# A change to a kernel

A Trainium2 kernel in raw Bass. Each change is traced through the code before it is run; then its result is given, and at the end why.

## The inputs

From the reference program:

~~~python
kernel_name = 'mk_seq_postln_d1_jaxref_r8_72d564'
_drawn_inputs = setup_inputs
def setup_inputs(seed: int=0):
    np.random.seed(seed)
    _w = jnp.asarray
    def _L0_attn_setup():
        import jax, jax.numpy as jnp
        import numpy as np
        EMBED_DIM = 256
        NUM_HEADS = 16
        HEAD_DIM = EMBED_DIM // NUM_HEADS
        BASE = 10000.0
        def rotate_half(x):
            half = x.shape[-1] // 2
            x1, x2 = (x[..., :half], x[..., half:])
            return jnp.concatenate([-x2, x1], axis=-1)
        def apply_rope(x, base=BASE):
            S, Dh = (x.shape[-2], x.shape[-1])
            inv_freq = 1.0 / base ** (jnp.arange(0, Dh, 2, dtype=jnp.float32) / Dh)
            t = jnp.arange(S, dtype=jnp.float32)
            freqs = jnp.einsum('i,j->ij', t, inv_freq)
            emb = jnp.concatenate([freqs, freqs], axis=-1)
            return x * jnp.cos(emb) + rotate_half(x) * jnp.sin(emb)
        key = jax.random.key(seed)
        ks = jax.random.split(key, 9)
        B, S, D = (2, 256, EMBED_DIM)
        xavier = lambda k, shape: jax.random.uniform(k, shape, jnp.float32, -1.0, 1.0) * float(np.sqrt(6.0 / (shape[0] + shape[1])))
        return {'x': jax.random.normal(ks[0], (B, S, D), jnp.float32), 'q_w': xavier(ks[1], (D, D)), 'k_w': xavier(ks[2], (D, D)), 'v_w': xavier(ks[3], (D, D)), 'q_b': jnp.zeros((D,), jnp.float32), 'k_b': jnp.zeros((D,), jnp.float32), 'v_b': jnp.zeros((D,), jnp.float32), 'out_w': xavier(ks[4], (D, D)), 'out_b': jnp.zeros((D,), jnp.float32)}
    _L0_attn_in = _L0_attn_setup()
    def _L0_ffn_setup():
        import jax, jax.numpy as jnp
        import numpy as np
        B, S, H, E, I, TOPK = (1, 128, 256, 16, 128, 2)
        SCALE = 1.0
        key = jax.random.key(seed)
        k0, k1, k2, k3 = jax.random.split(key, 4)
        hidden_states = jax.random.normal(k0, (B, S, H), dtype=jnp.float32)
        gate_w = jax.random.normal(k1, (E, H), dtype=jnp.float32) * 0.02
        gate_up_proj = jax.random.normal(k2, (E, H, 2 * I), dtype=jnp.float32) / np.sqrt(H)
        down_proj = jax.random.normal(k3, (E, I, H), dtype=jnp.float32) / np.sqrt(I)
        return {'hidden_states': hidden_states, 'gate_w': gate_w, 'gate_up_proj': gate_up_proj, 'down_proj': down_proj}
    _L0_ffn_in = _L0_ffn_setup()
    _d = {'L0_attn_x': _L0_attn_in['x'], 'L0_attn_q_w': _L0_attn_in['q_w'], 'L0_attn_k_w': _L0_attn_in['k_w'], 'L0_attn_v_w': _L0_attn_in['v_w'], 'L0_attn_q_b': _L0_attn_in['q_b'], 'L0_attn_k_b': _L0_attn_in['k_b'], 'L0_attn_v_b': _L0_attn_in['v_b'], 'L0_attn_out_w': _L0_attn_in['out_w'], 'L0_attn_out_b': _L0_attn_in['out_b'], 'L0_ffn_gate_w': _L0_ffn_in['gate_w'], 'L0_ffn_gate_up_proj': _L0_ffn_in['gate_up_proj'], 'L0_ffn_down_proj': _L0_ffn_in['down_proj']}
    _x0 = _d['L0_attn_x']
    _d['L0_attn_x'] = jax.random.normal(jax.random.fold_in(jax.random.key(seed), 1), (16, 256, 256), dtype=_x0.dtype)
    del _x0
    return _d
def setup_inputs(seed=0):
    import zlib
    import numpy as np
    out = dict(_drawn_inputs(seed))
    spreads = {'L0_attn_q_b': (0.0, 0.1),
     'L0_attn_k_b': (0.0, 0.1),
     'L0_attn_v_b': (0.0, 0.1),
     'L0_attn_out_b': (0.0, 0.1)}
    factors = {}
    for name, (base, spread) in spreads.items():
        noise = np.random.default_rng([zlib.crc32(name.encode()), seed]).standard_normal(out[name].shape)
        drawn = base * np.exp(spread * noise) if base else spread * noise
        out[name] = jnp.asarray(drawn.astype(out[name].dtype))
    for name, factor in factors.items():
        out[name] = (out[name] * factor).astype(out[name].dtype)
    return out
~~~

## The kernel

This version passes the check below. Parts that the changes do not touch are left out, as marked.

~~~python
from contextlib import ExitStack
import concourse.bass as bass
import numpy as np
from concourse import mybir
ALU = mybir.AluOpType
ACT = mybir.ActivationFunctionType
AX = mybir.AxisListType
F32 = mybir.dt.float32
BF16 = mybir.dt.bfloat16
F16 = mybir.dt.float16
I32 = mybir.dt.int32
P = 128
B, S, D = 16, 256, 256
H, DH = 16, 16
E, I, TOPK = 16, 128, 2
TOK = B * S
TILES = TOK // P
KC = D // P
ST = S // P
EPS = 1e-5
SCALE = float(DH) ** -0.5
# ... lines 22 to 27 stand in the diff
_at = 0
for _name, _n in (("ident", P), ("before", P), ("cos", ST * P), ("sin", ST * P), ("rev", E), ("full", TILES),
                  ("lower", E * E), ("iota", P), ("blocks", NBLK), ("token", TILES)):
    CONST[_name] = (_at, _at + _n)
# ... lines 32 to 58 left out
def build(nc, x, xT, wqkT, wvT, woT, gateT, bqk, bv, bo, gup, down, const, out):
    x_t = x.rearrange("(t p) d -> p t d", p=P)
    out_t = out.rearrange("(t p) d -> p t d", p=P)
    xT_c = xT.rearrange("(c p) t -> p c t", p=P)
    planes_dram = nc.dram_tensor("planes_dram", (2, 4 * 3, P, S), BF16).ap()
    x1_dram = nc.dram_tensor("x1_dram", (TOK, D), F32).ap()
    ys_dram = nc.dram_tensor("ys_dram", (NBLK * P, D), F32).ap()
    x1_t = x1_dram.rearrange("(t p) d -> p t d", p=P)
    ys_t = ys_dram.rearrange("(b p) d -> p b d", p=P)
    with ExitStack() as ctx:
        def sb(name, shape, dt=F32):
            return ctx.enter_context(nc.sbuf_tensor(name, shape, dt))
        def sem(name):
            return ctx.enter_context(nc.semaphore(name))
        cst = sb("cst", [P, NCONST])
        def c(name):
            a, b = CONST[name]
            return cst[:, a:b]
        ident16 = sb("ident16", [P, P], BF16)
        before16 = sb("before16", [P, P], BF16)
# ... lines 79 to 85 stand in the diff
        gw = sb("gw", [P, KC, E])
        bqk_sb = sb("bqk_sb", [P, 2 * D])
        bv_sb = sb("bv_sb", [P, D])
        bo_sb = sb("bo_sb", [P, D])
        xT_qk = sb("xT_qk", [P, 2, KC, S])
        xT_v = sb("xT_v", [P, 2, KC, S])
        xn = sb("xn", [P, 2, ST, D])
        xb = sb("xb", [P, ST, D])
        qk = sb("qk", [P, ST, 2 * D])
        rope_a = sb("rope_a", [P, 2 * D])
        rope_b = sb("rope_b", [P, 2 * D])
        planes = sb("planes", [P, 2, ST, 3, 2 * D], BF16)
        planesT = sb("planesT", [P, 4, 3, S], BF16)
        stacks = sb("stacks", [P, 2, 2, 2, 8, S], BF16)
        V = sb("V", [P, 2, ST, H, 32])
# ... lines 101 to 106 left out
        attn = sb("attn", [P, ST, D])
        attnT = sb("attnT", [P, KC, S])
        y = sb("y", [P, ST, D])
        stats = sb("stats", [P, ST, 6])
        moments = sb("moments", [P, ST, 2])
        vareps = sb("vareps", [P, ST])
        rstd = sb("rstd", [P, ST])
        x1 = sb("x1", [P, 2, ST, D])
        x1T = sb("x1T", [P, KC, S])
        logits = sb("logits", [P, TILES, E])
# ... lines 117 to 124 stand in the diff
        r_a = probs_f[:, R:2 * R].rearrange("p (t e) -> p t e", e=E)
# ... lines 126 to 131 stand in the diff
        counts = sb("counts", [P, 4, E])
        slot_f = sb("slot_f", [P, 2, TILES])
        slot_i = sb("slot_i", [P, 2, TILES], I32)
        part_i = sb("part_i", [P, 2, 2, TILES], I32)
        part_f = sb("part_f", [P, 2, 2, TILES])
        oh_in = sb("oh_in", [P, 4, P], F16)
        oh_blk = sb("oh_blk", [P, 4, NBLK], F16)
        ids_f = sb("ids_f", [P, NBLK])
# ... lines 140 to 162 stand in the diff
        s_const, s_wqk, s_w, s_experts = (sem("const_loaded"), sem("qk_weights_loaded"), sem("weights_loaded"),
                                          sem("experts_loaded"))
        s_setup, s_setup_pool = sem("setup_vector"), sem("setup_pool")
        s_xqk = [sem(f"xT_qk_loaded{u}") for u in range(2)]
        s_xv = [sem(f"xT_v_loaded{u}") for u in range(2)]
        s_xn = [sem(f"xn_loaded{u}") for u in range(2)]
        s_planes_out = sem("planes_written")
        s_stack = [sem(f"stack_half_loaded{u}") for u in range(2)]
        s_mrows = [sem(f"max_rows_loaded{g}") for g in range(4)]
        s_x1_out = sem("x1_written")
        filled = {n: sem(f"filled_{n}") for n in NAMES}
        emptied = {n: sem(f"emptied_{n}") for n in NAMES}
        s_score, s_exp = sem("score_pair_filled"), sem("exp_pair_done")
        s_max, s_red = sem("max_head_filled"), sem("max_head_reduced")
        s_mhi, s_mpl = sem("max_high_plane"), sem("max_planes_done")
        s_rope = sem("rope_step")
        s_xb, s_inv = sem("x_with_bias"), sem("sums_inverted")
        s_stats, s_mom, s_ve, s_rstd, s_x1 = (sem("ln_stats"), sem("ln_moments"), sem("ln_var_eps"),
                                             sem("ln_rstd"), sem("x1_done"))
        s_rexp, s_r = sem("router_exp"), sem("router_step")
# ... lines 183 to 200 stand in the diff
        def wait_bank(pe, i, name):
            n = NAMES.index(name)
            for back in range(1, len(UNITS) * (MAXLAG + 2)):
                m = n - back
                turn = i + (m // len(UNITS))
                other = NAMES[m % len(UNITS)]
                if BANK[other] == BANK[name] and runs(turn, LAG[other]):
                    if isinstance(turn, int) and turn < 0:
# ... lines 209 to 215 left out
        def apart(engine):
            engine.nop(nofuse=True)
# ... lines 218 to 222 left out
        def _(sp):
            sp.dma_start(xT_qk[:, 0], xT_c[:, :, 0:S]).then_inc(s_xqk[0], 16)
            sp.dma_start(wqk[:], wqkT.rearrange("(c p) n -> p c n", p=P)).then_inc(s_wqk, 16)
            sp.dma_start(bqk_sb[:], bqk).then_inc(s_wqk, 16)
            sp.dma_start(cst[:], const).then_inc(s_const, 16)
            for dst, src in ((wv[:], wvT.rearrange("(c p) n -> p c n", p=P)),
                             (wo[:], woT.rearrange("(c p) n -> p c n", p=P)),
                             (gw[:], gateT.rearrange("(c p) n -> p c n", p=P)), (bv_sb[:], bv), (bo_sb[:], bo)):
                sp.dma_start(dst, src).then_inc(s_w, 16)
            def max_rows(i, g, lag, u):
                was_emptied(sp, i, f"mt{g}")
                dst = stacks[QROWS:SROWS, u, 0, g // 2, 4 * (g % 2):4 * (g % 2) + 4, :]
                sp.dma_start(dst, mT[:, g, :]).then_inc(s_mrows[g], 16)
# ... lines 236 to 246 left out
            def body(i, u):
# ... lines 248 to 253 left out
                if runs(i, 1):
                    if not isinstance(i, int) or i >= 3:
                        sp.wait_ge(filled["vv"], i - 2)
                    sp.dma_start(xT_v[:, 1 - u], xT_c[:, :, bass.ds((i - 1) * S, S)]).then_inc(s_xv[1 - u], 16)
                if runs(i, 3):
                    if not isinstance(i, int) or i >= 5:
                        sp.wait_ge(s_xb, i - 4)
                    sp.dma_start(xn[:, 1 - u], x_t[:, bass.ds((i - 3) * ST, ST), :]).then_inc(s_xn[1 - u], 16)
# ... lines 262 to 269 left out
                if runs(i, 1):
                    sp.wait_ge(s_planes_out, 16 * (i - 1) + 16)
                    if runs(i, 3):
                        sp.wait_ge(s_score, 8 * (i - 3) + 4)
# ... lines 274 to 276 left out
                if runs(i, 1):
                    if runs(i, 3):
                        sp.wait_ge(s_score, 8 * (i - 3) + 8)
# ... lines 280 to 282 left out
                if runs(i, 4):
                    sp.wait_ge(s_x1, ST * (i - 4) + ST)
                    sp.dma_start(x1_t[:, bass.ds((i - 4) * ST, ST), :], x1[:, u]).then_inc(s_x1_out, 16)
                if isinstance(i, int) and i == 2:
                    for chunk in range(KC):
                        sp.dma_start(wgu[:, chunk], gup[:, chunk * P:(chunk + 1) * P, :].rearrange("e p f -> p e f")
                                     ).then_inc(s_experts, 16)
                if isinstance(i, int) and i == B + 2:
                    sp.wait_ge(s_score, 8 * B)
                    sp.dma_start(wdn, down.rearrange("e p h -> p e h")).then_inc(s_experts, 16)
            iterations(sp, body)
            with sp.Fori(0, NBLK // 4) as trip:
                for u in range(4):
# ... lines 296 to 317 stand in the diff
            pool.memset(V[:], 0.0).then_inc(s_setup_pool, 1)
            pool.wait_ge(s_setup_pool, 2)
            pool.memset(V[:, :, :, :, DH:DH + 1], 1.0).then_inc(s_setup_pool, 1)
            pool.wait_ge(s_const, 16)
            pool.wait_ge(s_w, 16 * N_W_DMA)
            def rope(i, u, t):
# ... lines 324 to 330 left out
                if not isinstance(i, int) or n > 0:
                    pool.wait_ge(s_rope, n)
                pool.wait_ge(emptied[f"qk{t}"], i + 1)
                pool.tensor_tensor(a4, q4, cos, ALU.mult).then_inc(s_rope, 1)
                for lo, other in ((0, h), (h, 0)):
                    pool.tensor_tensor(b4[:, :, lo:lo + h], q4[:, :, other:other + h],
                                       sin[:, lo:lo + h].unsqueeze(1).to_broadcast([P, 4, h]),
                                       ALU.mult).then_inc(s_rope, 1)
                pool.wait_ge(s_rope, n + 3)
                pool.tensor_tensor(rope_a[:], rope_a[:], rope_b[:], ALU.add).then_inc(s_rope, 1)
# ... lines 341 to 344 left out
                pool.tensor_scalar(planes[:, u, t, 0], rope_a[:], 1.0, 0.0, ALU.mult, ALU.add).then_inc(s_rope, 1)
                pool.wait_ge(s_rope, n + 5)
                pool.tensor_tensor(rope_b[:], rope_a[:], planes[:, u, t, 0], ALU.subtract).then_inc(s_rope, 1)
                pool.wait_ge(s_rope, n + 6)
                apart(pool)
                pool.tensor_scalar(planes[:, u, t, 1], rope_b[:], 1.0, 0.0, ALU.mult, ALU.add).then_inc(s_rope, 1)
                pool.wait_ge(s_rope, n + 7)
                pool.tensor_tensor(planes[:, u, t, 2], rope_b[:], planes[:, u, t, 1], ALU.subtract).then_inc(s_rope, 1)
            def body(i, u):
                if runs(i, 4):
                    b = i - 4
                    pool.wait_ge(s_xn[u], 8 * (b - u) + 16)
                    if not isinstance(i, int) or i >= 5:
                        pool.wait_ge(emptied["op"], b)
                    pool.tensor_tensor(xb[:], xn[:, u], bo_sb[:].unsqueeze(1).to_broadcast([P, ST, D]),
                                       ALU.add).then_inc(s_xb, 1)
                if runs(i, 0):
                    rope(i, u, 0)
                    rope(i, u, 1)
                if runs(i, 4):
                    b = i - 4
                    pool.wait_ge(s_mom, ST * b + ST)
# ... lines 367 to 420 stand in the diff
                is_filled(act, i, name)
                nc.scalar.copy(dst, src).then_inc(emptied[name], 1)
            def exp(b, pair, first):
                slot = pair % 4
# ... lines 425 to 427 left out
                elif not first:
                    act.wait_ge(filled[f"pv{(pair + 4) // 2}"], b)
                nc.scalar.activation(probs[:, slot], ps_score[:, pair % 2], ACT.Exp, scale=SCALE).then_inc(s_exp, 1)
            def body(i, u):
                for step in range(8):
# ... lines 433 to 435 left out
                    for s, name, ulag in UNITS:
# ... lines 437 to 446 left out
                        elif name[:2] == "tp":
                            l = int(name[2])
                            if not isinstance(i, int) or i >= 2:
                                act.wait_ge(s_planes_out, 16 * (i - 1))
                            empty(i, name, planesT[:, :, l, :], unit(name, BF16).rearrange("p (c t) -> p c t", c=4))
                        elif name == "at":
                            empty(i, name, attnT[:], unit(name).rearrange("p (c t) -> p c t", c=KC))
                        elif name == "xt":
                            empty(i, name, x1T[:], unit(name).rearrange("p (c t) -> p c t", c=KC))
# ... lines 456 to 491 stand in the diff
            V_.memset(ones16[:], 1.0).then_inc(s_setup, 1)
            pair = float(np.array([0x3F803F80], np.uint32).view(np.float32)[0])
            k_rows = stacks[QROWS:P, :, 1].rearrange("p a c h t -> p a (c h t)").bitcast(F32)
            V_.memset(k_rows, pair).then_inc(s_setup, 1)
            dve.wait_ge(s_const, 16)
            V_.tensor_copy(ident16[:], c("ident")).then_inc(s_setup, 1)
            V_.tensor_copy(before16[:], c("before")).then_inc(s_setup, 1)
# ... lines 499 to 506 left out
            def max_planes(b, g):
# ... lines 508 to 511 left out
                V_.tensor_tensor(mplanes[:, g, :, 1, :], m, mplanes[:, g, :, 0, :], ALU.subtract).then_inc(s_mpl, 1)
            def unit_out(i, u, name):
                b = i - LAG[name]
                is_filled(dve, i, name)
                if name[:2] == "qk":
# ... lines 517 to 519 left out
                    V_.tensor_tensor(qk[:, t], unit(name), bqk_sb[:], ALU.add).then_inc(emptied[name], 1)
                elif name == "vv":
                    V_.tensor_tensor(V[:, u, :, :, 0:DH], unit(name).rearrange("p (t h d) -> p t h d", t=ST, h=H),
                                     bv_sb[:].rearrange("p (h d) -> p h d", h=H).unsqueeze(1).to_broadcast([P, ST, H, DH]),
                                     ALU.add).then_inc(emptied[name], 1)
                elif name[:2] == "tr":
                    t = int(name[2])
                    r = unit(name).rearrange("p (h j) -> p h j", j=32)
                    V_.reciprocal(inv[:, t, :], r[:, :, DH:DH + 1].rearrange("p h j -> p (h j)")).then_inc(s_inv, 1)
                    dve.wait_ge(s_inv, ST * b + t + 1)
                    V_.tensor_tensor(attn[:, t].rearrange("p (h d) -> p h d", h=H), r[:, :, 0:DH],
                                     inv[:, t, :].unsqueeze(2).to_broadcast([P, H, DH]), ALU.mult).then_inc(emptied[name], 1)
# ... lines 532 to 617 left out
            done(V_.tensor_tensor(ends, c("blocks")[0:1].unsqueeze(2).to_broadcast([1, NBLK, E]),
                                  counts[0:1, 2, :].unsqueeze(1).to_broadcast([1, NBLK, E]), ALU.is_ge))
            done(V_.reduce_sum(be_f[:], ends, X))
            V_.tensor_scalar(be_i[:], be_f[:], float(E - 1), None, ALU.min).then_inc(s_route, 1)
            n = 0
            for t in range(TILES):
                for k in range(TOPK):
# ... lines 625 to 628 left out
                    V_.tensor_scalar(oh_blk[:, n % 4], blocks16[:], part_f[:, 0, k, t:t + 1],
                                     c("token")[:, t:t + 1], ALU.is_equal, ALU.mult).then_inc(s_oh, 1)
                    n += 1
# ... lines 632 to 697 stand in the diff
            ident = c("ident")
            def scores(b, pair, par, first):
                if pair % 2 == 0:
                    pe.wait_ge(s_mrows[pair // 2], 16 * b + 16)
                if not first:
                    pe.wait_ge(s_exp, 8 * b + pair - 1)
                for n in range(2):
                    head = 2 * pair + n
                    for kt in range(ST):
                        mm = T.matmul(ps_score[:, pair % 2, 2 * n + kt, :],
                                      stacks[0:SROWS, par, 1, head // 8, head % 8, kt * P:(kt + 1) * P],
                                      stacks[0:SROWS, par, 0, head // 8, head % 8, :], start=True, stop=True)
                mm.then_inc(s_score, 1)
            def max_scores(b, head, par, first):
# ... lines 712 to 715 left out
                for qt in range(ST):
                    mm = T.matmul(ps_max[:, head % 2, qt, :],
                                  stacks[0:QROWS, par, 0, head // 8, head % 8, qt * P:(qt + 1) * P],
                                  stacks[0:QROWS, par, 1, head // 8, head % 8, :], start=True, stop=True)
                mm.then_inc(s_max, 1)
            def fill(i, u, name):
                b, par = i - LAG[name], (u + LAG[name]) % 2
                wait_bank(pe, i, name)
                if name[:2] == "qk":
                    t = int(name[2])
                    pe.wait_ge(s_xqk[par], 8 * (b - par) + 16)
                    for k in range(KC):
                        mm = T.matmul(unit(name), xT_qk[:, par, k, t * P:(t + 1) * P], wqk[:, k, :],
                                      start=(k == 0), stop=(k == KC - 1))
                elif name == "vv":
                    pe.wait_ge(s_xv[par], 8 * (b - par) + 16)
                    for t in range(ST):
                        for k in range(KC):
                            mm = T.matmul(unit(name)[:, t * D:(t + 1) * D], xT_v[:, par, k, t * P:(t + 1) * P],
                                          wv[:, k, :], start=(k == 0), stop=(k == KC - 1))
                elif name[:2] == "tp":
# ... lines 737 to 739 left out
                    for t in range(ST):
                        for q in range(4):
                            mm = T.transpose(out4[:, q, t * P:(t + 1) * P], planes[:, par, t, l, q * P:(q + 1) * P],
                                             ident16[:])
                elif name[:2] == "mt":
                    g = int(name[2])
                    pe.wait_ge(s_mpl, 4 * b + g + 1)
                    for qt in range(ST):
                        mm = T.transpose(unit(name, BF16)[0:8, qt * P:(qt + 1) * P],
                                         mplanes[:, g, qt].rearrange("p l h -> p (l h)"), ident16[:])
                elif name[:2] == "pv":
# ... lines 751 to 753 left out
                    for kt in range(ST):
                        for n in range(4):
                            pair = 2 * g + n // 2
                            mm = T.matmul(unit(name)[32 * n:32 * n + 32, 0:S], V[:, par, kt, 4 * g + n, :],
                                          probs[:, pair % 4, 2 * (n % 2) + kt, :], start=(kt == 0), stop=(kt == ST - 1))
                elif name[:2] == "tr":
                    t = int(name[2])
                    was_emptied(pe, b + LAG["pv3"], "pv3")
                    for g in range(4):
                        mm = T.transpose(unit(name)[:, g * P:(g + 1) * P], outT[:, par, g, t * P:(t + 1) * P], ident)
                elif name in ("at", "xt"):
# ... lines 765 to 769 left out
                    for k in range(KC):
                        for t in range(ST):
                            mm = T.transpose(unit(name)[:, k * S + t * P:k * S + (t + 1) * P],
                                             src[:, t, k * P:(k + 1) * P], ident)
                elif name in ("op", "lg"):
                    before, lhs, w, n = ("at", attnT, wo, D) if name == "op" else ("xt", x1T, gw, E)
                    was_emptied(pe, b + LAG[before], before)
                    for t in range(ST):
                        for k in range(KC):
                            mm = T.matmul(unit(name)[:, t * n:(t + 1) * n], lhs[:, k, t * P:(t + 1) * P], w[:, k, :],
                                          start=(k == 0), stop=(k == KC - 1))
                mm.then_inc(filled[name], 1)
# ... lines 782 to 799 left out
            pe.wait_ge(s_route, 1)
            pos = ps_max[:, 0].rearrange("p t s -> p (t s)")
            T.matmul(pos, before16[:], chosen16[:].rearrange("p t e -> p (t e)"), start=True, stop=False)
            for t in range(TILES - 1):
                after = TILES - 1 - t
                mm = T.matmul(pos[:, (t + 1) * E:].rearrange("p (t e) -> p t e", e=E), ones16[:],
                              chosen16[:, t:t + 1, :].to_broadcast([P, after, E]), start=False, stop=(after == 1))
            mm.then_inc(s_pos, 1)
            for t in range(TILES):
                mm = T.matmul(ps_max[:, 1, 0, 0:E], ones16[:], chosen16[:, t, :], start=(t == 0), stop=(t == TILES - 1))
            mm.then_inc(s_pos, 1)
            for n in range(TILES * TOPK):
                pe.wait_ge(s_oh, 2 * n + 2)
                T.matmul(ps_unit[:, 0, 0:NBLK], oh_in[:, n % 4], oh_blk[:, n % 4], start=(n == 0),
                         stop=(n == TILES * TOPK - 1)).then_inc(s_ohu, 1)
# ... lines 815 to 849 stand in the diff
                        pe.wait_ge(s_ye, b - 1)
                    T.matmul(ps_unit[:, u, 0:D], interT[:, u, :],
# ... lines 852 to 863 stand in the diff
        lo, hi = CONST[name]
        a[:, lo:hi] = np.asarray(v, np.float32).reshape(-1, hi - lo)
    p = np.arange(P)
    put("ident", np.eye(P))
# ... lines 868 to 873 left out
    for name, v in (("cos", cos), ("sin", sin)):
        v = np.repeat(v.reshape(ST, P, DH, 1), 8, axis=3).transpose(1, 0, 2, 3)
# ... lines 876 to 916 left out
~~~

## The check

Each version is built for the chip and then run in the instruction-level simulator with its race detector on. The run must end, and the outputs must be finite and agree with the reference within bounds. A version can fail by a data race, a semaphore race, a deadlock, NaN or inf, wrong values, a read of memory that it has not written, or a refusal by the build. The simulator fills memory that was never written with NaN and refuses most reads of bytes that still belong to an earlier tile.

## Change 1, to the kernel above

~~~diff
--- before.py
+++ after.py
@@ -22,6 +22,8 @@
 NBLK = (TOK * TOPK + E * (P - 1)) // P
 NBLK += NBLK % 2
 ID0 = TOK // 2
+GT = 4
+GROUPS = TILES // GT
 QROWS = 6 * DH
 SROWS = QROWS + 2
 CONST = {}
@@ -79,7 +81,7 @@
         ones16 = sb("ones16", [P, P], BF16)
         iota16 = sb("iota16", [P, P], F16)
         blocks16 = sb("blocks16", [P, NBLK], F16)
-        half_neg = sb("half_neg", [P, 2])
+        half_neg = sb("half_neg", [P, GT])
         wqk = sb("wqk", [P, KC, 2 * D])
         wv = sb("wv", [P, KC, D])
         wo = sb("wo", [P, KC, D])
@@ -117,8 +119,7 @@
         wgu = sb("wgu", [P, KC, E, 2 * I])
         late = stacks[:].rearrange("p a b c h t -> p (a b c h t)").bitcast(F32)
         wdn = late[:, 0:E * D].rearrange("p (e h) -> p e h", e=E)
-        y_top = late[:, E * D:E * D + 8 * D].rearrange("p (a k h) -> p a k h", a=4, k=TOPK)
-        x1b = late[:, E * D + 8 * D:E * D + 12 * D].rearrange("p (a h) -> p a h", a=4)
+        y_top = late[:, E * D:2 * E * D].rearrange("p (u a k h) -> p u a k h", u=2, a=GT, k=TOPK)
         probs_f = probs[:].rearrange("p a b s -> p (a b s)")
         R = TILES * E
         r_p = probs_f[:, 0:R].rearrange("p (t e) -> p t e", e=E)
@@ -126,6 +127,8 @@
         r_b = probs_f[:, 2 * R:3 * R].rearrange("p (t e) -> p t e", e=E)
         r_oh = [probs_f[:, (3 + k) * R:(4 + k) * R].rearrange("p (t e) -> p t e", e=E) for k in range(2)]
         r_big = probs_f[:, 5 * R:5 * R + NBLK * E]
+        x1b = probs_f[:, 0:2 * GT * D].rearrange("p (u a h) -> p u a h", u=2, a=GT)
+        o = probs_f[:, 2 * GT * D:4 * GT * D].rearrange("p (u a h) -> p u a h", u=2, a=GT)
         col = sb("col", [P, 8, TILES])
         w_top = sb("w_top", [P, 2, TILES])
         chosen16 = sb("chosen16", [P, TILES, E], BF16)
@@ -140,23 +143,19 @@
         ids_i = sb("ids_i", [P, NBLK], I32)
         be_f = sb("be_f", [1, NBLK])
         be_i = sb("be_i", [1, NBLK], I32)
-        id_cur = sb("id_cur", [P, 4], I32)
-        xg = sb("xg", [P, 4, D])
+        id_cur = sb("id_cur", [P, 8], I32)
+        xg = planes[:].rearrange("p u t l n -> p (u t l n)").bitcast(F32)[:, 0:8 * D].rearrange("p (a h) -> p a h", a=8)
         xgT = sb("xgT", [P, 2, KC, P])
-        expg = sb("expg", [P, 2, I])
-        den = sb("den", [P, I])
-        rec = sb("rec", [P, I])
-        sg = sb("sg", [P, I])
+        sg = sb("sg", [P, 2, I])
         inter = sb("inter", [P, 2, I])
         interT = sb("interT", [P, 2, P])
         yb = sb("yb", [P, 4, D])
-        slot_cur = sb("slot_cur", [P, 4, 2], I32)
-        z = sb("z", [P, 4, D])
-        z_stats = sb("z_stats", [P, 4, 6])
-        z_moments = sb("z_moments", [P, 4, 2])
-        z_var = sb("z_var", [P, 4])
-        z_rs = sb("z_rs", [P, 4])
-        o = sb("o", [P, 4, D])
+        slot_cur = sb("slot_cur", [P, 2, TOPK, GT], I32)
+        z = sb("z", [P, 2, GT, D])
+        z_stats = sb("z_stats", [P, 2, GT, 6])
+        z_moments = sb("z_moments", [P, 2, GT, 2])
+        z_var = sb("z_var", [P, 2, GT])
+        z_rs = sb("z_rs", [P, 2, GT])
         ps_score = ctx.enter_context(nc.psum_tensor("ps_score", [P, 2, 4, S], F32))
         ps_max = ctx.enter_context(nc.psum_tensor("ps_max", [P, 2, ST, S], F32))
         ps_unit = ctx.enter_context(nc.psum_tensor("ps_unit", [P, 2, 512], F32))
@@ -183,18 +182,17 @@
         s_pos = sem("positions_filled")
         s_oh, s_ohu = sem("one_hots_done"), sem("one_hots_used")
         s_route = sem("routing_done")
-        s_idc, s_xg = sem("block_ids_copied"), [sem(f"rows_gathered{u}") for u in range(4)]
+        s_idc, s_xg = sem("block_ids_copied"), [sem(f"rows_gathered{u}") for u in range(8)]
         s_xt, s_xte = sem("block_xT_filled"), sem("block_xT_emptied")
-        s_gu, s_ge, s_den, s_rec, s_sg, s_in = (sem("gate_up_filled"), sem("gate_exp_done"), sem("gate_den_done"),
-                                                sem("gate_rec_done"), sem("gate_silu_done"), sem("inter_done"))
+        s_gu, s_sg, s_in = sem("gate_up_filled"), sem("gate_silu_done"), sem("inter_done")
         s_it, s_ite = sem("interT_filled"), sem("interT_emptied")
         s_y, s_ye = sem("block_y_filled"), sem("block_y_emptied")
         s_ys = [sem(f"block_y_written{u}") for u in range(4)]
-        s_slc, s_yt = sem("slots_copied"), [sem(f"y_gathered{u}") for u in range(4)]
-        s_x1b = [sem(f"x1_reloaded{u}") for u in range(4)]
+        s_slc, s_yt = sem("slots_copied"), [[sem(f"y_gathered{u}_{n}") for n in range(GT)] for u in range(2)]
+        s_x1b = [sem(f"x1_reloaded{u}") for u in range(2)]
         s_z, s_zs, s_zm, s_zv, s_zr, s_o = (sem("z_step"), sem("z_stats"), sem("z_moments"), sem("z_var_eps"),
                                             sem("z_rstd"), sem("out_done"))
-        s_out = [sem(f"out_written{u}") for u in range(4)]
+        s_out = [sem(f"out_written{u}") for u in range(2)]
         def unit(name, dt=F32):
             bank = ps_unit[:, BANK[name], :]
             return bank if dt == F32 else bank.bitcast(dt)
@@ -296,22 +294,27 @@
                     b = 4 * trip + u
                     sp.wait_ge(s_ye, b + 1)
                     sp.dma_start(ys_t[:, bass.ds(b, 1), :], yb[:, u:u + 1, :]).then_inc(s_ys[u], 16)
-            def reload(t, u):
-                sp.dma_start(x1b[:, u:u + 1, :], x1_t[:, bass.ds(t, 1), :]).then_inc(s_x1b[u], 16)
-            for u in range(4):
-                reload(u, u)
-            with sp.Fori(0, TILES // 4 - 1) as trip:
-                for u in range(4):
-                    t = 4 * trip + u
-                    sp.wait_ge(s_o, t + 1)
-                    sp.dma_start(out_t[:, bass.ds(t, 1), :], o[:, u:u + 1, :]).then_inc(s_out[u], 16)
-                    reload(t + 4, u)
-            for u in range(4):
-                t = TILES - 4 + u
-                sp.wait_ge(s_o, t + 1)
-                sp.dma_start(out_t[:, t:t + 1, :], o[:, u:u + 1, :]).then_inc(s_out[u], 16)
-            for u in range(4):
-                sp.wait_ge(s_out[u], 16 * TILES // 4)
+            def reload(g, u):
+                sp.dma_start(x1b[:, u], x1_t[:, bass.ds(GT * g, GT), :]).then_inc(s_x1b[u], 16)
+            def store(g, u):
+                sp.wait_ge(s_o, GT * g + GT)
+                sp.dma_start(out_t[:, bass.ds(GT * g, GT), :], o[:, u]).then_inc(s_out[u], 16)
+            sp.wait_ge(s_route, 3)
+            for g in range(2):
+                reload(g, g)
+            with sp.Fori(0, GROUPS // 2 - 1) as trip:
+                for u in range(2):
+                    g = 2 * trip + u
+                    sp.wait_ge(s_z, 2 * GT * g + 2 * GT)
+                    reload(g + 2, u)
+                    store(g, u)
+            store(GROUPS - 2, 0)
+            for n in range(0, GT, 2):
+                t = TILES - GT + n
+                sp.wait_ge(s_o, t + 2)
+                sp.dma_start(out_t[:, t:t + 2, :], o[:, 1, n:n + 2]).then_inc(s_out[1], 16)
+            sp.wait_ge(s_out[0], 16 * GROUPS // 2)
+            sp.wait_ge(s_out[1], 16 * (GROUPS // 2 - 1 + GT // 2))
         @block.gpsimd
         def _(pool):
             pool.memset(half_neg[:], -0.5).then_inc(s_setup_pool, 1)
@@ -367,54 +370,51 @@
                     apart(pool)
                     pool.tensor_scalar(vareps[:], moments[:, :, 1], 1.0, EPS, ALU.mult, ALU.add).then_inc(s_ve, 1)
                     pool.wait_ge(s_ve, b + 1)
-                    pool.tensor_tensor(rstd[:], vareps[:], half_neg[:], ALU.pow).then_inc(s_rstd, 1)
+                    pool.tensor_tensor(rstd[:], vareps[:], half_neg[:, 0:ST], ALU.pow).then_inc(s_rstd, 1)
             iterations(pool, body)
             pool.wait_ge(s_route, 3)
             pool.wait_ge(s_x1_out, 16 * B)
-            def gather(b, u, first):
+            def gather(b, u, group, first):
+                if u % 4 == 0:
+                    pool.wait_ge(s_idc, group + 1)
                 if not first:
-                    pool.wait_ge(s_xt, b - 3)
-                pool.tensor_copy(id_cur[:, u:u + 1], ids_i[:, bass.ds(b, 1)]).then_inc(s_idc, 1)
-                pool.wait_ge(s_idc, b + 1)
+                    pool.wait_ge(s_xt, b - 7)
                 apart(pool)
                 pool.indirect_dma_start(out=xg[:, u, :], out_offset=None, in_=x1_dram,
                                         in_offset=bass.IndirectOffsetOnAxis(ap=id_cur[:, u:u + 1], axis=0)
                                         ).then_inc(s_xg[u], 16)
-            for b in range(4):
-                gather(b, b, True)
-            with pool.Fori(0, NBLK // 4 - 1) as trip:
-                for u in range(4):
-                    gather(4 * trip + (4 + u), u, False)
+            for u in range(8):
+                gather(u, u, u // 4, True)
+            with pool.Fori(0, NBLK // 8 - 1) as trip:
+                for u in range(8):
+                    gather(8 * trip + (8 + u), u, 2 * trip + (2 + u // 4), False)
             for u in range(4):
                 pool.wait_ge(s_ys[u], 16 * NBLK // 4)
-            def top(t, u, first):
-                if not first:
-                    pool.wait_ge(s_z, 2 * (t - 4) + 2)
-                pool.tensor_copy(slot_cur[:, u, :], slot_i[:, :, bass.ds(t, 1)].rearrange("p k o -> p (k o)")
-                                 ).then_inc(s_slc, 1)
-                pool.wait_ge(s_slc, t + 1)
-                for k in range(TOPK):
-                    apart(pool)
-                    pool.indirect_dma_start(out=y_top[:, u, k, :], out_offset=None, in_=ys_dram,
-                                            in_offset=bass.IndirectOffsetOnAxis(ap=slot_cur[:, u, k:k + 1], axis=0)
-                                            ).then_inc(s_yt[u], 16)
-            def z_rstd(t, u):
-                pool.wait_ge(s_zm, t + 1)
+            def top(g, u, first):
+                pool.wait_ge(s_slc, g + 1)
+                for n in range(GT):
+                    if not first:
+                        pool.wait_ge(s_z, 2 * GT * (g - 2) + 4 * (n // 2) + 4)
+                    for k in range(TOPK):
+                        apart(pool)
+                        pool.indirect_dma_start(out=y_top[:, u, n, k, :], out_offset=None, in_=ys_dram,
+                                                in_offset=bass.IndirectOffsetOnAxis(ap=slot_cur[:, u, k, n:n + 1], axis=0)
+                                                ).then_inc(s_yt[u][n], 16)
+            def z_rstd(g, u):
+                pool.wait_ge(s_zm, GT * g + GT)
                 apart(pool)
-                pool.tensor_scalar(z_var[:, u:u + 1], z_moments[:, u, 1:2], 1.0, EPS, ALU.mult, ALU.add).then_inc(s_zv, 1)
-                pool.wait_ge(s_zv, t + 1)
-                pool.tensor_tensor(z_rs[:, u:u + 1], z_var[:, u:u + 1], half_neg[:, 0:1], ALU.pow).then_inc(s_zr, 1)
-            for t in range(4):
-                top(t, t, True)
-                if t == 3:
-                    z_rstd(0, 0)
-            with pool.Fori(0, TILES // 4 - 1) as trip:
-                for u in range(4):
-                    t = 4 * trip + (4 + u)
-                    top(t, u, False)
-                    z_rstd(t - 3, (u + 1) % 4)
-            for t in range(TILES - 3, TILES):
-                z_rstd(t, t % 4)
+                pool.tensor_scalar(z_var[:, u], z_moments[:, u, :, 1], 1.0, EPS, ALU.mult, ALU.add).then_inc(s_zv, 1)
+                pool.wait_ge(s_zv, g + 1)
+                pool.tensor_tensor(z_rs[:, u], z_var[:, u], half_neg[:], ALU.pow).then_inc(s_zr, 1)
+            top(0, 0, True)
+            top(1, 1, True)
+            z_rstd(0, 0)
+            with pool.Fori(0, GROUPS // 2 - 1) as trip:
+                for u in range(2):
+                    g = 2 * trip + (2 + u)
+                    top(g, u, False)
+                    z_rstd(g - 1, 1 - u)
+            z_rstd(GROUPS - 1, 1)
         @block.scalar
         def _(act):
             def empty(i, name, dst, src):
@@ -456,36 +456,45 @@
             iterations(act, body)
             act.wait_ge(emptied["lg"], B)
             nc.scalar.activation(r_p, logits[:], ACT.Exp, scale=-1.0).then_inc(s_rexp, 1)
+            act.wait_ge(s_route, 3)
+            def ids_copy(g, h):
+                nc.scalar.copy(id_cur[:, 4 * h:4 * h + 4], ids_i[:, bass.ds(4 * g, 4)]).then_inc(s_idc, 1)
             def xT_out(b, u):
                 act.wait_ge(s_xt, b + 1)
                 if not isinstance(b, int) or b >= 2:
                     act.wait_ge(s_gu, b - 1)
-                nc.scalar.copy(xgT[:, u].rearrange("p c t -> p (c t)"), ps_score[:, 1, 2 * u, :]).then_inc(s_xte, 1)
-            def gate_exp(b, u):
+                nc.scalar.copy(xgT[:, u].rearrange("p c t -> p (c t)"), ps_score[:, 0, 2 * u, :]).then_inc(s_xte, 1)
+            def silu(b, u):
                 act.wait_ge(s_gu, b + 1)
                 if not isinstance(b, int) or b >= 2:
-                    act.wait_ge(s_den, b - 1)
-                nc.scalar.activation(expg[:, u, :], ps_score[:, 0, 2 * u, 0:I], ACT.Exp, scale=-1.0).then_inc(s_ge, 1)
-            def y_out(b, u, u4):
-                act.wait_ge(s_y, b + 1)
-                if not isinstance(b, int) or b >= 4:
-                    act.wait_ge(s_ys[u4], 4 * (b - u4))
-                nc.scalar.copy(yb[:, u4, :], ps_unit[:, u, 0:D]).then_inc(s_ye, 1)
-            def blk(k, u4):
+                    act.wait_ge(s_in, b - 1)
+                nc.scalar.activation(sg[:, u, :], ps_score[:, 1, 2 * u, 0:P], ACT.Silu).then_inc(s_sg, 1)
+            def blk(k, u8, trip8):
                 full = not isinstance(k, int)
+                if u8 % 4 == 0 and (full or k + 4 < NBLK) and (full or k > 0):
+                    ids_copy(2 * trip8 + (u8 // 4 + 1), (u8 // 4 + 1) % 2)
                 if full or k < NBLK:
-                    xT_out(k, u4 % 2)
+                    xT_out(k, u8 % 2)
                 if full or 0 <= k - 1 < NBLK:
-                    gate_exp(k - 1, (u4 - 1) % 2)
-                if full or 0 <= k - 4 < NBLK:
-                    y_out(k - 4, u4 % 2, u4)
+                    silu(k - 1, (u8 - 1) % 2)
+            ids_copy(0, 0)
+            ids_copy(1, 1)
             for k in range(8):
-                blk(k, k % 4)
-            with act.Fori(0, NBLK // 4 - 2) as trip:
-                for u4 in range(4):
-                    blk(4 * trip + (8 + u4), u4)
-            for k in range(NBLK, NBLK + 4):
-                blk(k, k % 4)
+                blk(k, k, 0)
+            with act.Fori(0, NBLK // 8 - 2) as trip:
+                for u8 in range(8):
+                    blk(8 * trip + (8 + u8), u8, trip + 1)
+            for k in range(NBLK - 8, NBLK + 1):
+                blk(k, k % 8, k // 8)
+            def slots_copy(g, u, first):
+                if not first:
+                    act.wait_ge(s_z, 2 * GT * (g - 1))
+                nc.scalar.copy(slot_cur[:, u], slot_i[:, :, bass.ds(GT * g, GT)]).then_inc(s_slc, 1)
+            slots_copy(0, 0, True)
+            slots_copy(1, 1, True)
+            with act.Fori(0, GROUPS // 2 - 1) as trip:
+                for u in range(2):
+                    slots_copy(2 * trip + (2 + u), u, False)
         @block.vector
         def _(dve):
             V_ = nc.vector
@@ -632,66 +641,78 @@
             dve.wait_ge(s_ohu, TILES * TOPK)
             done(V_.tensor_scalar(ids_f[:], ps_unit[:, 0, 0:NBLK], float(ID0), None, ALU.add))
             V_.tensor_copy(ids_i[:], ids_f[:]).then_inc(s_route, 1)
-            def silu(b, u):
-                gate, up = ps_score[:, 0, 2 * u, 0:I], ps_score[:, 0, 2 * u, I:2 * I]
-                dve.wait_ge(s_ge, b + 1)
-                V_.tensor_scalar(den[:], expg[:, u, :], 1.0, None, ALU.add).then_inc(s_den, 1)
-                dve.wait_ge(s_den, b + 1)
-                V_.reciprocal(rec[:], den[:]).then_inc(s_rec, 1)
-                dve.wait_ge(s_rec, b + 1)
-                V_.tensor_tensor(sg[:], gate, rec[:], ALU.mult).then_inc(s_sg, 1)
+            def gated(b, u):
                 dve.wait_ge(s_sg, b + 1)
                 if not isinstance(b, int) or b >= 2:
                     dve.wait_ge(s_it, b - 1)
-                V_.tensor_tensor(inter[:, u, :], up, sg[:], ALU.mult).then_inc(s_in, 1)
+                V_.tensor_tensor(inter[:, u, :], ps_score[:, 1, 2 * u, I:2 * I], sg[:, u, :], ALU.mult).then_inc(s_in, 1)
             def interT_out(b, u):
                 dve.wait_ge(s_it, b + 1)
                 if not isinstance(b, int) or b >= 2:
                     dve.wait_ge(s_y, b - 1)
                 V_.tensor_copy(interT[:, u, :], ps_max[:, u, 0, 0:P]).then_inc(s_ite, 1)
+            def y_out(b, u, u4):
+                dve.wait_ge(s_y, b + 1)
+                if not isinstance(b, int) or b >= 4:
+                    dve.wait_ge(s_ys[u4], 4 * (b - u4))
+                V_.tensor_copy(yb[:, u4, :], ps_unit[:, u, 0:D]).then_inc(s_ye, 1)
             def blk(k, u4):
                 full = not isinstance(k, int)
+                if full or 0 <= k - 2 < NBLK:
+                    interT_out(k - 2, u4 % 2)
+                if full or 0 <= k - 1 < NBLK:
+                    gated(k - 1, (u4 - 1) % 2)
                 if full or 0 <= k - 3 < NBLK:
-                    interT_out(k - 3, (u4 - 3) % 2)
-                if full or 0 <= k - 1 < NBLK:
-                    silu(k - 1, (u4 - 1) % 2)
+                    y_out(k - 3, (u4 - 3) % 2, (u4 - 3) % 4)
             for k in range(8):
                 blk(k, k % 4)
             with dve.Fori(0, NBLK // 4 - 2) as trip:
                 for u4 in range(4):
                     blk(4 * trip + (8 + u4), u4)
-            for k in range(NBLK, NBLK + 4):
+            for k in range(NBLK, NBLK + 3):
                 blk(k, k % 4)
-            def combine(t, u):
-                dve.wait_ge(s_x1b[u], 4 * (t - u) + 16)
-                dve.wait_ge(s_yt[u], 8 * (t - u) + 32)
-                V_.scalar_tensor_tensor(out=z[:, u, :], in0=y_top[:, u, 0, :], scalar=w_top[:, 0, bass.ds(t, 1)],
-                                        in1=x1b[:, u, :], op0=ALU.mult, op1=ALU.add).then_inc(s_z, 1)
-                dve.wait_ge(s_z, 2 * t + 1)
-                V_.scalar_tensor_tensor(out=z[:, u, :], in0=y_top[:, u, 1, :], scalar=w_top[:, 1, bass.ds(t, 1)],
-                                        in1=z[:, u, :], op0=ALU.mult, op1=ALU.add).then_inc(s_z, 1)
-                dve.wait_ge(s_z, 2 * t + 2)
-                V_.bn_stats(z_stats[:, u, :], z[:, u, :]).then_inc(s_zs, 1)
-                dve.wait_ge(s_zs, t + 1)
-                apart(dve)
-                V_.bn_aggr(z_moments[:, u, :], z_stats[:, u, :]).then_inc(s_zm, 1)
-            def final(t, u, first):
-                dve.wait_ge(s_zr, t + 1)
+            def combine(g, u):
+                dve.wait_ge(s_x1b[u], 8 * (g - u) + 16)
+                for n in range(0, GT, 2):
+                    for k in range(TOPK):
+                        for m in (n, n + 1):
+                            if k == 0:
+                                dve.wait_ge(s_yt[u][m], 16 * (g - u) + 32)
+                                if not isinstance(g, int) or g >= 2:
+                                    dve.wait_ge(s_o, GT * (g - 2) + m + 1)
+                            else:
+                                dve.wait_ge(s_z, 2 * GT * g + 2 * n + (m - n) + 1)
+                            V_.scalar_tensor_tensor(out=z[:, u, m, :], in0=y_top[:, u, m, k, :],
+                                                    scalar=w_top[:, k, bass.ds(GT * g + m, 1)],
+                                                    in1=x1b[:, u, m, :] if k == 0 else z[:, u, m, :],
+                                                    op0=ALU.mult, op1=ALU.add).then_inc(s_z, 1)
+                    for m in (n, n + 1):
+                        dve.wait_ge(s_z, 2 * GT * g + 2 * n + 2 + (m - n) + 1)
+                        V_.bn_stats(z_stats[:, u, m, :], z[:, u, m, :]).then_inc(s_zs, 1)
+                    for m in (n, n + 1):
+                        dve.wait_ge(s_zs, GT * g + m + 1)
+                        apart(dve)
+                        V_.bn_aggr(z_moments[:, u, m, :], z_stats[:, u, m, :]).then_inc(s_zm, 1)
+            def final(g, u, first):
+                dve.wait_ge(s_zr, g + 1)
                 if not first:
-                    dve.wait_ge(s_out[u], 4 * (t - u))
-                V_.tensor_scalar(o[:, u, :], z[:, u, :], z_moments[:, u, 0:1], z_rs[:, u:u + 1],
-                                 ALU.subtract, ALU.mult).then_inc(s_o, 1)
-            for t in range(8):
-                combine(t, t % 4)
-                if t >= 3:
-                    final(t - 3, (t - 3) % 4, t < 7)
-            with dve.Fori(0, TILES // 4 - 2) as trip:
-                for u in range(4):
-                    t = 4 * trip + (8 + u)
-                    combine(t, u)
-                    final(t - 3, (u + 1) % 4, False)
-            for t in range(TILES - 3, TILES):
-                final(t, t % 4, False)
+                    dve.wait_ge(s_out[u], 8 * (g - u))
+                for n in range(GT):
+                    V_.tensor_scalar(o[:, u, n, :], z[:, u, n, :], z_moments[:, u, n, 0:1], z_rs[:, u, n:n + 1],
+                                     ALU.subtract, ALU.mult).then_inc(s_o, 1)
+            combine(0, 0)
+            combine(1, 1)
+            final(0, 0, True)
+            combine(2, 0)
+            final(1, 1, True)
+            combine(3, 1)
+            final(2, 0, False)
+            with dve.Fori(0, GROUPS // 2 - 2) as trip:
+                for u in range(2):
+                    g = 2 * trip + (4 + u)
+                    combine(g, u)
+                    final(g - 1, 1 - u, False)
+            final(GROUPS - 1, 1, False)
         @block.tensor
         def _(pe):
             T = nc.tensor
@@ -815,35 +836,35 @@
             pe.wait_ge(s_experts, 16 * (KC + 1))
             def expert(b):
                 return pe.value_load(be_i[0:1, bass.ds(b, 1)], min_val=0, max_val=E - 1)
-            def blk(k, u4):
+            def blk(k, u8):
                 full = not isinstance(k, int)
                 if full or k < NBLK:
-                    u = u4 % 2
-                    pe.wait_ge(s_xg[u4], 4 * (k - u4) + 16)
+                    u = u8 % 2
+                    pe.wait_ge(s_xg[u8], 2 * (k - u8) + 16)
                     if full or k >= 2:
                         pe.wait_ge(s_xte, k - 1)
                     for n in range(KC):
-                        mm = T.transpose(ps_score[:, 1, 2 * u, n * P:(n + 1) * P], xg[:, u4, n * P:(n + 1) * P], ident)
+                        mm = T.transpose(ps_score[:, 0, 2 * u, n * P:(n + 1) * P], xg[:, u8, n * P:(n + 1) * P], ident)
                     mm.then_inc(s_xt, 1)
                 if full or 0 <= k - 1 < NBLK:
-                    b, u = k - 1, (u4 - 1) % 2
+                    b, u = k - 1, (u8 - 1) % 2
                     e = expert(b)
                     pe.wait_ge(s_xte, b + 1)
                     if full or b >= 2:
                         pe.wait_ge(s_in, b - 1)
                     for n in range(KC):
-                        mm = T.matmul(ps_score[:, 0, 2 * u, :], xgT[:, u, n, :],
+                        mm = T.matmul(ps_score[:, 1, 2 * u, :], xgT[:, u, n, :],
                                       wgu[:, n, bass.ds(e, 1), :].rearrange("p e f -> p (e f)"),
                                       start=(n == 0), stop=(n == KC - 1))
                     mm.then_inc(s_gu, 1)
-                if full or 0 <= k - 3 < NBLK:
-                    b, u = k - 3, (u4 - 3) % 2
+                if full or 0 <= k - 2 < NBLK:
+                    b, u = k - 2, u8 % 2
                     pe.wait_ge(s_in, b + 1)
                     if full or b >= 2:
                         pe.wait_ge(s_ite, b - 1)
                     T.transpose(ps_max[:, u, 0, 0:P], inter[:, u, :], ident).then_inc(s_it, 1)
-                if full or 0 <= k - 4 < NBLK:
-                    b, u = k - 4, u4 % 2
+                if full or 0 <= k - 3 < NBLK:
+                    b, u = k - 3, (u8 - 3) % 2
                     e = expert(b)
                     pe.wait_ge(s_ite, b + 1)
                     if full or b >= 2:
@@ -852,12 +873,12 @@
                              wdn[:, bass.ds(e, 1), :].rearrange("p e f -> p (e f)"),
                              start=True, stop=True).then_inc(s_y, 1)
             for k in range(8):
-                blk(k, k % 4)
-            with pe.Fori(0, NBLK // 4 - 2) as trip:
-                for u4 in range(4):
-                    blk(4 * trip + (8 + u4), u4)
-            for k in range(NBLK, NBLK + 4):
-                blk(k, k % 4)
+                blk(k, k)
+            with pe.Fori(0, NBLK // 8 - 1) as trip:
+                for u8 in range(8):
+                    blk(8 * trip + (8 + u8), u8)
+            for k in range(NBLK, NBLK + 3):
+                blk(k, k % 8)
 def constants():
     a = np.zeros((P, NCONST), np.float32)
     def put(name, v):
~~~

### Trace

1. Hunks in order.
   - Constants: GT = 4. TILES = 32, so GROUPS = 8. NBLK = 10224 // 128 = 79, made even: 80.
   - `half_neg` widens to [P, 4].
   - `y_top` takes the upper half of `late`; `x1b` and `o` move into `probs_f`; `xg` moves into `planes`.
   - `id_cur` gets 8 columns; `slot_cur`, `z*` and `sg` are reshaped; `expg`, `den`, `rec` go.
   - Semaphores: `s_xg` eight, `s_yt` 2x4, `s_x1b` and `s_out` two each; `s_ge`, `s_den`, `s_rec` go.
   - SP: reload and store by group of four tiles.
   - Pool: gathers eight deep; index copies leave it; `z_rstd` works by group.
   - ACT: `ids_copy`, `xT_out`, `silu`, `slots_copy`.
   - DVE: `gated`, `interT_out`, `y_out`, grouped `combine` and `final`.
   - PE: xT and gate/up swap halves of `ps_score`; lags become 2 and 3; unroll becomes 8.

2. Do the aliases fit? `stacks` holds 2·2·2·8·256 = 16384 bf16 = 8192 floats. `wdn` takes 0:4096, and `y_top`, 2·4·2·256 = 4096 floats, takes 4096:8192, an exact fit. `planes` holds 2·2·3·512 = 6144 bf16 = 3072 floats, and `xg` needs 2048. The `probs` allocation is not printed, but four slots each receive a [4, 256] score slice, and the fp32 views give 4096 floats. `x1b` uses 0:2048 and `o` 2048:4096. Net SBUF use falls.

3. Who last used those bytes? `planes` is read by the `tp` transposes; the gather follows `pool.wait_ge(s_route, 3)`, set by the `ids_i` copy, downstream of PE's later routing matmuls. The routing temporaries in `probs_f` are DVE's, and SP's new `sp.wait_ge(s_route, 3)` precedes the first reload into them. `stacks` is likewise long idle when `top` starts.

4. Does SP read `x1_dram` before its writes land? SP has no printed wait on `s_x1_out` here. The reload still follows the ys loop, whose first `sp.wait_ge(s_ye, b + 1)` descends from y, gate/up, transpose, `s_xg` and finally Pool's `pool.wait_ge(s_x1_out, 16 * B)`. That chain orders it.

5. Index copies. `ids_copy(0, 0)` and `(1, 1)` come first. At k=4 ACT copies group 2 into half 0; k=8 (trip8=1) group 3 into half 1; k=12 group 4 into half 0; k=68 group 18; k=72 (trip8=9) group 19 into half 1. k=76 and k=80 are excluded by `k + 4 < NBLK`. Twenty groups are covered. Is a half overwritten under a gather? Before the copy at k, ACT passed `xT_out(k-1)`, so `s_xt >= k`, and PE had waited for those gathers' `s_xg`. No overlap. The values are at most about ten thousand, exact even in fp32.

6. Gathers: b=0..7, then 9 trips to b=79. Slot reuse waits `s_xt >= b - 7`, so block b-8 has been transposed. PE waits `2 * (k - u8) + 16`: 16 for k<8, 32 for k=8, 160 for k=72..79. Ten increments of 16 match, one in flight per semaphore.

7. PSUM banks. xT uses `ps_score[:, 0, 2u]`, banks 0 and 1; gate/up uses `ps_score[:, 1, 2u]`, banks 2 and 3; interT uses the two `ps_max` banks; y the two of `ps_unit`. xT(k) waits `s_xte >= k-1`. Gate/up(b) waits `s_in >= b-1`; could ACT still be reading? `gated` waits `s_sg`, so silu(b-2) is finished. `silu` and `gated` on one bank run in sequence by the same wait. The inter transpose waits `s_ite >= b-1`, and y waits `s_ye >= b-1`. No two engines meet in a bank.

8. SBUF reuse there: `sg` by `s_in >= b-1`, `inter` by `s_it >= b-1`, `interT` by `s_y >= b-1`, `xgT` by `s_gu >= b-1`. `yb` waits `4 * (b - u4)`: at k=8, b=5, u4=1, giving 16, the first write of slot 1. `gated` has one PSUM input, `sg` being SBUF, which is legal. `Silu` is a listed ScalarE function per the Trainium skill's activation page.

9. Is there a cycle in the pipeline? In PE round k: xT(k), gu(k-1), tr(k-2), y(k-3). tr(k-2) needs gated(k-2), in DVE round k-1, needing silu(k-2) in ACT round k-1 and gu(k-2) in PE round k-1. y(k-3) needs interT(k-3), from DVE round k-1. DVE round k needs tr(k-2), then silu(k-1), then y(k-3), all from PE or ACT round k or earlier. All dependencies go back. Tails: PE and DVE run k=80..82 and ACT ends at 80; b=79 gets y at k=82 with u=(2-3)%2=1. Counts reach 80.

10. PE's loop now holds sixteen `value_load`s against eight. Could registers run out? The straight-line prologue already issued eleven; allocation is not printed and the Trainium skill does not say. This stays an open risk, not a finding.

11. Output counters. `s_z` gains 8 per group. Pair n=2: k=0 gives 8g+5 and 8g+6, k=1 gives 8g+7 and 8g+8; the waits 8g+5+(m-n) and 8g+7+(m-n) match. `top` waits 8(g-2)+4 or +8, exactly when that pair's `y_top` is consumed. `s_yt[u][n]` gains 32 per group: 32 for g=0, 64 for g=2. `s_x1b`: 16, then 32. `slots_copy(2)` waits 8, the end of combine(0), whose `s_yt` waits show the slot reads done.

12. `z` reuse waits `s_o >= 4(g-2)+m+1`. `z_moments`, `z_var` and `z_rs` reuse follows the same chain through `s_zm`. `o` reuse waits `s_out[u] >= 8 * (g - u)`: 16 at g=2, 48 at g=7. The last group's two stores raise `s_out[1]` to 48+32 = 80, SP's final wait; `s_out[0]` ends at 64. The halves wait `s_o` at 30 and 32 and touch different `o` tiles.

13. Output deadlock? combine(0), combine(1), final(0) needs `z_rstd(0)`, which follows top(1) with no wait on final. top(2) needs combine(0). final(1) needs `z_rstd(1)` after top(2). combine(3) needs reload(3), after store(0), after final(0). combine(7) needs reload(7), after store(4), whose final(4) precedes combine(6). Progress holds.

14. Forecast: no fault stands in the printed lines. The riskiest new access is the reload into `probs_f` and from `x1_dram`, closed by `sp.wait_ge(s_route, 3)` and by the ys loop before it. Register pressure on PE and ScalarE's new function and integer copies leave modest doubt; a pass is expected.

Verdict before the run: it passes the check (chance of passing: 83 in 100).

### Result

The version passed the check.

## Why change 1 passed

A near version failed with a data race:

~~~text
RaceCondition: Single-core race (core 0)
WRITE(z) without proper synchronization with prior op READ(z) which is DVE instruction #1072, but this WRITE is only synchronized with DVE instructions through #1069.
Prior Instruction I-3807 : DVE TensorScalarPtr wait:S[z_rstd]>=1 out=[dt.float32@probs_set+2048:[[4096, 128], [1, 256]]] in=[dt.float32@z_set:[[2048, 128], [1, 256]], dt.float32@z_moments_set:[[16, 128], [1, 1]], dt.float32@z_rs_set:[[8, 128], [1, 1]]] op0=AluOpType.subtract reverse0=False op1=AluOpType.mult reverse1=False apply_transpose=False is_tensor_scalar_addr=False is_scalar_tensor_tensor=False is_tensor_tensor_scan=False negate_second_output=False  update:S[out_done]++1
[cut]
~~~

From that version to this one:

~~~diff
--- before.py
+++ after.py
@@ -679,4 +679,6 @@
                             if k == 0:
                                 dve.wait_ge(s_yt[u][m], 16 * (g - u) + 32)
+                                if not isinstance(g, int) or g >= 2:
+                                    dve.wait_ge(s_o, GT * (g - 2) + m + 1)
                             else:
                                 dve.wait_ge(s_z, 2 * GT * g + 2 * n + (m - n) + 1)
~~~

The near version breaks where a `z` slot is reused. `final(g - 2)` reads `z[:, u, n, :]` and `combine(g)` overwrites it, both on VectorE.

In the kernel before the change, SP ran `sp.wait_ge(s_o, t + 1)` before `reload(t + 4, u)`. `combine`'s wait on `s_x1b[u]` therefore also proved that the old `final` had finished. Now SP reloads after `sp.wait_ge(s_z, 2 * GT * g + 2 * GT)` and stores afterwards. The Pool gathers also follow `s_z`. For g = 2 both waits reach back only to combine(0), so neither orders final(0).

The added `dve.wait_ge(s_o, GT * (g - 2) + m + 1)` restores the order: 1, 2, 3, 4 for m = 0 to 3.

The near version lacks only this wait and the `if` that guards it. Its message names I-3807, a subtract/mult that waits `S[z_rstd]>=1` and writes `probs_set+2048`. That is `final(0)` for n = 0. The unordered WRITE is not printed; likely it is combine(2)'s first write, m = 0.

The deciding rule comes from the message: the checker wants proper synchronization even between two DVE instructions when one writes what the other reads. The skill pages give stale reads after a write on one engine, not this write after a read. The near version's effect on a chip was not run.

The trace in hindsight. The forecast was right. Step 12 decided it: "`z` reuse waits `s_o >= 4(g-2)+m+1`" names the exact wait whose removal races, though it does not say that the moved reload had dropped the earlier protection. Step 14 ranked the reload into `probs_f` as riskiest; the near run points at `z` instead.

One sentence of step 3 is false: it calls the routing temporaries in `probs_f` DVE's, but ScalarE writes `r_p` there in `nc.scalar.activation(r_p, logits[:], ACT.Exp, scale=-1.0)`, and `x1b` now covers those bytes. Its conclusion was not upset, since the run passed with the reload behind `sp.wait_ge(s_route, 3)`. The recounted values hold: 80 blocks, `s_z` 8 per group, `s_out[1]` ending at 80, reload(7) after store(4).

Step 2 inferred the unprinted size of `probs`; the message's row of 4096 and offset 2048 confirm it. Step 10 rested on unprinted register allocation; the pass settles that for the build. Behaviour on a chip was not run.

To carry over. When a reload is moved ahead of the store and waits on an earlier step, list what its old wait also proved: here it ordered the reuse of another buffer on VectorE, which then needed its own semaphore wait.
